# A change to a kernel

A Trainium2 kernel in raw Bass. Each change is traced through the code before it is run; then its result is given, and at the end why.

## The inputs

From the reference program:

~~~python
kernel_name = 'mk_lm_tower_d1_tok_ids1024_r4_bf1a18'
~~~

The reference program's inputs, by name, type and shape:

~~~text
x: int32 [4, 1024]
L0_tok_emb_table: float32 [50257, 256]
L0_attn_norm1_w: float32 [256]
L0_attn_norm1_b: float32 [256]
L0_attn_wq: float32 [256, 256]
L0_attn_bq: float32 [256]
L0_attn_wk: float32 [256, 256]
L0_attn_bk: float32 [256]
L0_attn_wv: float32 [256, 256]
L0_attn_bv: float32 [256]
L0_attn_wg: float32 [256, 256]
L0_attn_bg: float32 [256]
L0_attn_wo: float32 [256, 256]
L0_attn_bo: float32 [256]
L0_attn_gn_w: float32 [256]
L0_attn_gn_b: float32 [256]
L0_attn_norm2_w: float32 [256]
L0_attn_norm2_b: float32 [256]
L0_attn_w_in: float32 [256, 1364]
L0_attn_b_in: float32 [1364]
L0_attn_w_out: float32 [682, 256]
L0_attn_b_out: float32 [256]
L0_ffn_gate_w: float32 [256, 32]
L0_ffn_gate_b: float32 [32]
L0_ffn_w1: float32 [32, 256, 1024]
L0_ffn_b1: float32 [32, 1024]
L0_ffn_w2: float32 [32, 1024, 256]
L0_ffn_b2: float32 [32, 256]
~~~

## The kernel

This version passes the check below. Parts that the changes do not touch are left out, as marked.

~~~python
import concourse.bass as bass
from concourse import mybir
from contextlib import ExitStack
import numpy as np
f32 = mybir.dt.float32
f32r = mybir.dt.float32r
bf16 = mybir.dt.bfloat16
i32 = mybir.dt.int32
u32 = mybir.dt.uint32
ALU = mybir.AluOpType
ACT = mybir.ActivationFunctionType
AX = mybir.AxisListType
P = 128
B, S, D = 4, 1024, 256
T = B * S
KD = D // P
H, HD = 16, 16
J = 4
GT = J * P
G = T // GT
HID = 682
NH = -(-HID // P)
HW = [min(P, HID - n * P) for n in range(NH)]
E, F, C = 32, 1024, 308
MF = F // P
SP_ = 104
SJ = 3
CP = SP_ * SJ
ROW = D + 2
EPS = 1e-5
DUMP = CP
V_N1W, V_N1B, V_BQ, V_BK, V_BG, V_GNW, V_GNB, V_N2W, V_N2B = range(0, 18, 2)
V_BU = 18
V_BGL = V_BU + NH
V_ALL = V_BGL + NH
K_PE = 0
K_Q = K_PE + 8 * D
K_K = K_Q + KD * P
K_BD = K_K + KD * P
K_CAUSAL = K_BD + KD * P
K_ID = K_CAUSAL + P
K_STRICT = K_ID + P
K_IOTA = K_STRICT + P
K_TOK = K_IOTA + E
K_PAR = K_TOK + 8
K_ALL = K_PAR + 4
# ... lines 47 to 70 left out
def build(nc, idx, emb, consts, empty, vecs, rows, wq, wk, wv, wg, wo, w_in, w_out, gate_w, gate_b, w1, b1, w2, b2,
          out, xe):
    ctx = ExitStack()
    with ctx:
        place = [ctx]
        def sb(name, shape, dt=f32):
            return place[-1].enter_context(nc.sbuf_tensor(name, shape, dt))
        def sem(name):
            return ctx.enter_context(nc.semaphore(name))
# ... lines 80 to 83 left out
        B1 = sb("B1", [P, E, MF])
        B2 = sb("B2", [P, E, KD])
        W1 = sb("W1", [P, KD, F])
        W2 = sb("W2", [P, MF, D])
# ... lines 88 to 93 left out
        ones = sb("ones", [P, P], bf16)
        half = sb("half", [P, 64])
        euler = sb("euler", [P, J])
# ... lines 97 to 104 left out
        idxg = sb("idxg", [P, J], i32)
# ... lines 106 to 114 left out
        vz = sb("vz", [P, J, H * 4 * HD])
# ... lines 116 to 135 left out
        oacc = sb("oacc", [P, E], bf16)
# ... lines 137 to 163 left out
        bank = [ctx.enter_context(nc.psum_tensor(f"bank{n}", [P, 512], f32)) for n in range(8)]
        in_small, in_w, in_ffn, in_moe, in_empty = (sem(n) for n in ("in_small", "in_w", "in_ffn", "in_moe", "in_empty"))
        consts_set = sem("consts_set")
        strict_set = sem("strict_set")
        passed = sem("passed")
        slots_empty = sem("slots_empty")
        idx_in, emb_landed = sem("idx_in"), sem("emb_landed")
        h_set, stats_h, ve_h_set, va_h_set, r1_set, r2_set, a_set, an_set, abo_set = (
            sem(n) for n in ("h_set", "stats_h", "ve_h_set", "va_h_set", "r1_set", "r2_set", "a_set", "an_set", "abo_set"))
        xT_full, xT_taken = sem("xT_full"), sem("xT_taken")
        qk_full, qk_taken = sem("qk_full"), sem("qk_taken")
        gate_full, gate_taken = sem("gate_full"), sem("gate_taken")
        v_full, v_taken = sem("v_full"), sem("v_taken")
# ... lines 177 to 180 left out
        ret_full, ret_taken = sem("ret_full"), sem("ret_taken")
# ... lines 182 to 187 left out
        u_full, u_taken, g_full, prod_set = sem("u_full"), sem("u_taken"), sem("g_full"), sem("prod_set")
# ... lines 189 to 199 left out
        w1_in, w2_in = sem("w1_in"), sem("w2_in")
        w1h_set, w1l_set = sem("w1h_set"), sem("w1l_set")
        w2h_set, w2l_set = sem("w2h_set"), sem("w2l_set")
        meta_set = sem("meta_set")
        heh_set, hel_set = sem("heh_set"), sem("hel_set")
# ... lines 205 to 207 left out
        y_full, y_taken = sem("y_full"), sem("y_taken")
        yt_full, yt_taken = sem("yt_full"), sem("yt_taken")
        added = sem("added")
        block = ctx.enter_context(nc.Block())
        def wait(eng, s, n):
            if isinstance(n, int) and n <= 0:
                return
            eng.wait_ge(s, n)
        def wait_apart(eng, s, n):
            wait(eng, s, n)
            if not isinstance(n, int):
                eng.sem_inc(passed, 1)
        def own_columns(j, g, n):
            whole = vz[:, j, g * 256:g * 256 + 16]
            return bass.AP(whole.tensor, whole.offset, [list(whole.ap[0]), [256, n], [4 * HD + HD, 4], [1, HD]])
        def steps(eng, step):
            step(0, 0, True, False, True, 0)
            with eng.Fori(0, (G - 2) // 2) as i:
                for r in range(2):
                    step(i * 2 + (1 + r), (1 + r) % 2, True, True, True, i + r)
            step(G - 1, 1, True, True, False, G // 2 - 1)
            step(G, 0, False, True, False, G // 2)
        def experts(eng, part):
            part(0, 0, True, False, 1)
            part(1, 1, False, False, 1)
            with eng.Fori(0, (E - 4) // 2) as i:
                for r in range(2):
                    part(i * 2 + (2 + r), r, False, False, i + 2)
            part(E - 2, 0, False, False, E // 2)
            part(E - 1, 1, False, True, E // 2)
        @block.sync
        def _(sp):
            sp.dma_start(const[:, :], consts).then_inc(in_small, 16)
            sp.dma_start(vec[:, :], vecs).then_inc(in_small, 16)
            sp.dma_start(row[:, :, :], rows.partition_broadcast(P)).then_inc(in_small, 16)
            sp.dma_start(gb[:, :], gate_b.partition_broadcast(P)).then_inc(in_small, 16)
            sp.dma_start(Gw[:, :, :], gate_w.rearrange("(k p) n -> p k n", p=P)).then_inc(in_small, 16)
            for dst, src in ((Wq, wq), (Wk, wk), (Wg, wg), (Wv, wv), (Wo, wo)):
                sp.dma_start(dst[:, :, :], src.rearrange("(k p) n -> p k n", p=P)).then_inc(in_w, 16)
            sp.dma_start(Win[:, :, :], w_in.rearrange("(k p) n -> p k n", p=P)).then_inc(in_ffn, 16)
            full = HID // P
            sp.dma_start(Wout[:, 0:full, :], w_out[0:full * P, :].rearrange("(k p) n -> p k n", p=P)).then_inc(in_ffn, 16)
            sp.dma_start(Wout[0:HID - full * P, full, :], w_out[full * P:HID, :]).then_inc(in_ffn, 16)
            sp.dma_start(emptyrow, empty.rearrange("p j n -> p (j n)")).then_inc(in_empty, 16)
            sp.wait_ge(in_empty, 16)
            sp.dma_start(xe.rearrange("(e p j) n -> p e (j n)", e=E, p=SP_),
                         emptyrow.unsqueeze(1).to_broadcast([SP_, E, SJ * ROW])).then_inc(slots_empty, 16)
            sp.dma_start(out[T:T + DUMP, :].rearrange("(p j) d -> p (j d)", p=SP_), emptyrow[:, 0:SJ * D]).then_inc(slots_empty, 16)
            sp.dma_start(B1[:, :, :], b1).then_inc(in_moe, 16)
            sp.dma_start(B2[:, :, :], b2).then_inc(in_moe, 16)
            sp.dma_start(W1[:, :, :], w1[0]).then_inc(w1_in, 16)
            sp.dma_start(W2[:, :, :], w2[0]).then_inc(w2_in, 16)
            out_g = out[0:T, :].rearrange("(g j p) d -> g p j d", j=J, p=P)
            def step(s, par, first, second, ahead, seq):
                if second:
                    wait(sp, hf_set, 2 * s)
                    sp.dma_start(out_g[s - 1], hf[:, :, :]).then_inc(out_done, 16)
            steps(sp, step)
            sp.wait_ge(scattered, 16 * 2 * J * G)
            xe_e = xe.rearrange("(e p j) n -> e p j n", e=E, p=SP_)
            def part(e, b, first, last, n):
                if first:
                    sp.dma_start(xr[0][:, :, :], xe_e[0]).then_inc(xr_in[0], 16)
                if last:
                    return
                if not first:
                    wait(sp, xeT_full, KD * e)
                    wait(sp, meta_set, e)
                sp.dma_start(xr[1 - b][:, :, :], xe_e[e + 1]).then_inc(xr_in[1 - b], 16)
                wait(sp, w1l_set, KD * (e + 1))
                sp.dma_start(W1[:, :, :], w1[e + 1]).then_inc(w1_in, 16)
                wait(sp, w2l_set, KD * (e + 1))
                sp.dma_start(W2[:, :, :], w2[e + 1]).then_inc(w2_in, 16)
            experts(sp, part)
            sp.wait_ge(out_done, 16 * G)
        @block.gpsimd
        def _(pool):
            pool.memset(half[:, :], -0.5).then_inc(consts_set, 1)
            pool.memset(euler[:, :], float(np.e)).then_inc(consts_set, 1)
            pool.memset(ones[:, :], 1.0).then_inc(consts_set, 1)
            pool.memset(oacc[:, :], 0.0).then_inc(consts_set, 1)
            pool.memset(vz[:, :, :], 0.0).then_inc(consts_set, 1)
            pool.wait_ge(consts_set, 5)
            pool.wait_ge(in_small, 16 * 5)
            def gather(g):
                wait_apart(pool, h_set, g)
                pool.dma_start(idxg[:, :], idx[g]).then_inc(idx_in, 16)
                wait_apart(pool, idx_in, 16 * (g + 1))
                for j in range(J):
                    pool.indirect_dma_start(emb_in[:, j, :], None, emb,
                                            bass.IndirectOffsetOnAxis(ap=idxg[:, j:j + 1], axis=0)).then_inc(emb_landed, 16)
            def head(g, par):
                wait_apart(pool, emb_landed, 16 * J * (g + 1))
                pool.tensor_tensor(hres[par][:, :, :], emb_in[:, :, :], pe_tab[:, J * par:J * par + J, :],
                                   ALU.add).then_inc(h_set, 1)
            def head_roots(g, par):
                wait_apart(pool, stats_h, g + 1)
                pool.tensor_scalar(ve_h, mv_h[:, :, 1], EPS, None, ALU.add).then_inc(ve_h_set, 1)
                wait_apart(pool, ve_h_set, g + 1)
                pool.tensor_tensor(r1, ve_h, half[:, 0:J], ALU.pow).then_inc(r1_set, 1)
                wait_apart(pool, r1_set, g + 1)
                pool.tensor_tensor(va_h, r1, r1, ALU.mult).then_inc(va_h_set, 1)
                wait_apart(pool, va_h_set, 3 * g + 1)
                pool.tensor_tensor(va_h, va_h, mv_h[:, :, 1], ALU.mult).then_inc(va_h_set, 1)
                wait_apart(pool, va_h_set, 3 * g + 2)
                pool.tensor_scalar(va_h, va_h, EPS, None, ALU.add).then_inc(va_h_set, 1)
                wait_apart(pool, va_h_set, 3 * g + 3)
                pool.tensor_tensor(r2, va_h, half[:, 0:J], ALU.pow).then_inc(r2_set, 1)
            def a_plus_bo(g, par):
                wait_apart(pool, an_set, g + 1)
                pool.tensor_tensor(a[par][:, :, :], a[par][:, :, :],
                                   row[:, 1, :].unsqueeze(1).to_broadcast([P, J, D]), ALU.add).then_inc(abo_set, 1)
            gather(0)
            head(0, 0)
            head_roots(0, 0)
            a_plus_bo(0, 0)
            def step(s, par, first, second, ahead, seq):
                p = s - 1
                if ahead:
                    gather(s + 1)
                if second:
                    wait_apart(pool, wo_taken, 2 * s)
                    wait_apart(pool, out_done, 16 * p)
                    wait_apart(pool, xt_set, p)
                    pool.tensor_tensor(hf[:, :, :], hres[1 - par][:, :, :], a[1 - par][:, :, :], ALU.add).then_inc(hx_add, 1)
                    wait_apart(pool, hx_add, s)
                    pool.tensor_tensor(hf[:, :, :], hf[:, :, :], row[:, 2, :].unsqueeze(1).to_broadcast([P, J, D]),
                                       ALU.add).then_inc(hx_set, 1)
                if ahead:
                    head(s + 1, 1 - par)
                    head_roots(s + 1, 1 - par)
                if first:
                    for n in range(2):
                        if n == 1 and ahead:
                            a_plus_bo(s + 1, 1 - par)
                        wait_apart(pool, gvar_set, 2 * s + n + 1)
                        gv = gvar[:, 32 * n:32 * n + 32]
                        pool.tensor_scalar(gv, gv, 1.0 / HD, EPS, ALU.mult, ALU.add).then_inc(gve_set, 1)
                        wait_apart(pool, gve_set, 2 * s + n + 1)
                        pool.tensor_tensor(grst[:, 32 * n:32 * n + 32], gv, half[:, 0:32], ALU.pow).then_inc(grst_set, 1)
                if second:
                    wait_apart(pool, stats_3, s)
                    pool.tensor_scalar(ve_3, mv_3[:, :, 1], EPS, None, ALU.add).then_inc(ve_3_set, 1)
                    wait_apart(pool, ve_3_set, s)
                    pool.tensor_tensor(r_3, ve_3, half[:, 0:J], ALU.pow).then_inc(r_3_set, 1)
                    wait_apart(pool, dl_set, s)
                    pool.tensor_tensor(ed, euler[:, :], dl, ALU.pow).then_inc(ed_set, 1)
                if first:
                    wait_apart(pool, stats_2, s + 1)
                    pool.tensor_scalar(ve_2, mv_2[:, :, 1], EPS, None, ALU.add).then_inc(ve_2_set, 1)
                    wait_apart(pool, ve_2_set, s + 1)
                    pool.tensor_tensor(r_2, ve_2, half[:, 0:J], ALU.pow).then_inc(r_2_set, 1)
                if second:
                    pool.wait_ge(slots_empty, 32)
                    wait_apart(pool, slot_set, s)
                    wait_apart(pool, wt_set, s)
                    for j in range(J):
                        for k in range(2):
                            pool.indirect_dma_start(
                                xe, bass.IndirectOffsetOnAxis(ap=slot[:, 2 * j + k:2 * j + k + 1], axis=0),
                                pl[:, j, k, :], None, bounds_check=E * CP - 1, oob_is_err=False).then_inc(scattered, 16)
            steps(pool, step)
            def part(e, b, first, last, n):
                if first:
                    pool.wait_ge(out_done, 16 * G)
                wait_apart(pool, xr_in[b], 16 * n)
                wait_apart(pool, added, 16 * SJ * e)
                pool.tensor_copy(meta[b][:, :, :], xr[b][:, :, D:ROW]).then_inc(meta_set, 1)
                wait_apart(pool, meta_set, e + 1)
                wait_apart(pool, yt_taken, SJ * (e + 1))
                for j in range(SJ):
                    pool.indirect_dma_start(
                        out, bass.IndirectOffsetOnAxis(ap=meta[b][:, j, 0:1].bitcast(i32), axis=0),
                        yw[:, j, :], None, compute_op=ALU.add).then_inc(added, 16)
            experts(pool, part)
            pool.wait_ge(added, 16 * SJ * E)
        @block.scalar
        def _(act):
            act.wait_ge(in_small, 16 * 5)
            def vcol(n):
                return vec[:, n:n + 1]
            def normed(g, par):
                wait(act, a_set, g + 1)
                wait(act, r2_set, g + 1)
                for j in range(J):
                    last = act.activation(an[:, j, :], a[par][:, j, :], ACT.Copy, scale=r2[:, j:j + 1])
                last.then_inc(an_set, 1)
# ... lines 395 to 401 left out
            def step(s, par, first, second, ahead, seq):
                p = s - 1
                def u(j):
                    if not second:
                        return
                    wait(act, u_full, NH * p + j + 1)
                    wait(act, prod_set, NH * p + max(j - 1, 0))
                    w = HW[j]
                    act.activation(su[0:w, j % 2, :], bank[4][0:w, :], ACT.Silu,
                                   bias=vec[0:w, V_BU + j:V_BU + j + 1]).then_inc(u_taken, 1)
                def take_ret(c):
                    if not first:
                        return
                    wait(act, ret_full, J * s + c + 1)
                    if c == 0:
                        wait(act, gn_set, 2 * s)
                    act.activation(ret[:, c, :], bank[6][:, 0:D], ACT.Copy).then_inc(ret_taken, 1)
                def squares(n):
                    if not first:
                        return
                    wait(act, xc_set, 2 * s + n + 1)
                    wait(act, gvar_set, 2 * s + n)
                    act.activation(sq[:, :, :], ret[:, 2 * n:2 * n + 2, :], ACT.Square).then_inc(sq_set, 1)
# ... lines 425 to 444 left out
                take_ret(0)
                u(2)
                take_ret(1)
                u(3)
                squares(0)
                take_ret(2)
                u(4)
                take_ret(3)
                if ahead:
                    normed(s + 1, 1 - par)
                u(5)
                squares(1)
                if first:
                    for m in range(KD):
                        wait(act, gnT_full, KD * s + m + 1)
                        act.activation(gnT[:, m, :], bank[m][:, :], ACT.Identity,
                                       scale=vcol(V_GNW + m), bias=vcol(V_GNB + m)).then_inc(gnT_taken, 1)
                if second:
# ... lines 463 to 467 left out
            steps(act, step)
            act.wait_ge(in_moe, 32)
            def part(e, b, first, last, n):
                def xe_high(e):
                    for k in range(KD):
                        wait(act, xeT_full, KD * e + k + 1)
                        act.activation(xeh[:, k, :], bank[4 + k][:, 0:CP], ACT.Copy).then_inc(xeh_set, 1)
                def w1_high(e):
                    wait(act, w1_in, 16 * (e + 1))
                    wait(act, h1_full, MF * e)
                    for k in range(KD):
                        act.activation(W1h[:, k, :], W1[:, k, :], ACT.Copy).then_inc(w1h_set, 1)
                def w2_high(e, k):
                    if k == 0:
                        wait(act, w2_in, 16 * (e + 1))
                        wait(act, y_full, KD * e)
                    act.activation(W2h[:, 4 * k:4 * k + 4, :], W2[:, 4 * k:4 * k + 4, :], ACT.Copy).then_inc(w2h_set, 1)
                def weighted(e, b):
                    wait(act, added, 16 * SJ * e)
                    wait(act, meta_set, e + 1)
                    for j in range(SJ):
                        wait(act, yt_full, SJ * e + max(j + 1, 2))
                        act.activation(yw[:, j, :], bank[4 + j // 2][0:SP_, (j % 2) * D:(j % 2 + 1) * D], ACT.Copy,
                                       scale=meta[b][:, j, 1:2]).then_inc(yt_taken, 1)
                if first:
                    xe_high(0)
                    w1_high(0)
                for m in range(MF):
                    wait(act, h1_full, MF * e + m + 1)
                    wait(act, hel_set, MF * e + m - 1 if m > 1 or not first else 0)
                    act.activation(he[:, m % 2, :], bank[m % 4][:, 0:CP], ACT.Gelu,
                                   bias=B1_col(e, m)).then_inc(h1_taken, 1)
                    if m == 1 or m == 3:
                        w2_high(e, m // 2)
                    if m == 5 and not first:
                        weighted(e - 1, 1 - b)
                if not last:
                    xe_high(e + 1)
                    w1_high(e + 1)
                else:
                    weighted(e, b)
            def B1_col(e, m):
                return B1[:, :, :].rearrange("p e m -> p (e m)")[:, bass.ds(e * MF + m, 1)]
            experts(act, part)
        @block.vector
        def _(dve):
            dve.wait_ge(in_small, 16 * 5)
            dve.tensor_copy(strict[:, :], const[:, K_STRICT:K_IOTA]).then_inc(strict_set, 1)
            dve.tensor_copy(tokf[:, :], tok0).then_inc(strict_set, 1)
            dve.wait_ge(consts_set, 5)
            def stats(x, st, mv, done, n_bn):
                for j in range(J):
                    last = dve.bn_stats(st[:, j, :], x[:, j, :])
                last.then_inc(bn, 1)
                wait_apart(dve, bn, n_bn)
                for j in range(J):
                    last = dve.bn_aggr(mv[:, j, :], st[:, j, :])
                last.then_inc(done, 1)
            def bn_count(s, first, second, ahead, which):
                n = 1 + (3 * s - 1 if not (isinstance(s, int) and s == 0) else 0)
                if isinstance(s, int) and s == G:
                    n = 1 + 3 * s - 2
                order = [ahead, second, first]
                return n + sum(order[:which + 1])
            def head_stats(g, par, n_bn):
                wait(dve, h_set, g + 1)
                stats(hres[par], st_h, mv_h, stats_h, n_bn)
            def head_norm(g, par):
                wait(dve, r1_set, g + 1)
                wait(dve, hx_add, g - 1)
                for j in range(J):
                    last = dve.tensor_scalar(a[par][:, j, :], hres[par][:, j, :], mv_h[:, j, 0:1], r1[:, j:j + 1],
                                             ALU.subtract, ALU.mult)
                last.then_inc(a_set, 1)
            head_stats(0, 0, 1)
            head_norm(0, 0)
            def step(s, par, first, second, ahead, seq):
                p = s - 1
                def glu(j):
                    if not second:
                        return
                    w = HW[j]
                    wait(dve, g_full, NH * p + j + 1)
                    wait(dve, u_taken, NH * p + j + 1)
                    dve.scalar_tensor_tensor(prodT[0:w, j, :], bank[5][0:w, :], vec[0:w, V_BGL + j:V_BGL + j + 1],
                                             su[0:w, j % 2, :], ALU.add, ALU.mult).then_inc(prod_set, 1)
# ... lines 554 to 560 left out
                def next_state(c):
                    if not first:
                        return
                    wait(dve, kv_full, J * s + c + 1)
                    if par == 0 and c == 0:
                        dve.tensor_tensor(state[:, :], bank[7][:, 0:D], bd_tab, ALU.mult).then_inc(state_set, 1)
                        return
                    dve.tensor_tensor(stmp[:, :], bank[7][:, 0:D], state[:, :], ALU.add).then_inc(kv_added, 1)
                    dve.wait_ge(kv_added, seq * 7 + (4 * par + c))
                    dve.tensor_tensor(state[:, :], stmp[:, :], bd_tab, ALU.mult).then_inc(state_set, 1)
                def gn_mean(n):
                    if not first:
                        return
                    r4 = ret[:, 2 * n:2 * n + 2, :].rearrange("p j (h d) -> p (j h) d", h=H)
                    gs = gsum[:, 32 * n:32 * n + 32]
                    wait(dve, ret_taken, J * s + 2 * n + 2)
                    dve.tensor_reduce(gs, r4, AX.X, ALU.add).then_inc(gsum_set, 1)
                    wait(dve, gsum_set, 2 * s + n + 1)
                    dve.scalar_tensor_tensor(r4, gs.unsqueeze(2).to_broadcast([P, 32, HD]), -1.0 / HD, r4,
                                             ALU.mult, ALU.add).then_inc(xc_set, 1)
                def gn_var(n):
                    if not first:
                        return
                    wait(dve, sq_set, 2 * s + n + 1)
                    if n == 0:
                        wait(dve, grst_set, 2 * s)
                    dve.tensor_reduce(gvar[:, 32 * n:32 * n + 32],
                                      sq[:, :, :].rearrange("p j (h d) -> p (j h) d", h=H), AX.X, ALU.add).then_inc(gvar_set, 1)
# ... lines 589 to 613 left out
                next_state(1)
                mask(2)
                glu(3)
                gn_mean(0)
                next_state(2)
                mask(3)
                glu(4)
                gn_var(0)
                next_state(3)
                if ahead:
                    head_norm(s + 1, 1 - par)
                glu(5)
                gn_mean(1)
                gn_var(1)
                if second:
                    wait(dve, hx_set, s)
                    for i in range(2):
                        wait(dve, o_full, 2 * p + i + 1)
                        dve.tensor_tensor(hf[:, 2 * i:2 * i + 2, :], bank[4 + i][:, :].rearrange("p (j d) -> p j d", j=2),
                                          hf[:, 2 * i:2 * i + 2, :], ALU.add).then_inc(hf_set, 1)
# ... lines 634 to 650 left out
                if first:
                    for m in range(KD):
                        wait(dve, gnT_taken, KD * s + m + 1)
                        dve.tensor_tensor(gnT[:, m, :], gnT[:, m, :], gateT[:, m, :], ALU.mult).then_inc(gg_set, 1)
                def residual(i):
                    if not first:
                        return
                    wait(dve, abo_set, s + 1)
                    wait(dve, wo_full, 2 * s + i + 1)
                    dve.tensor_tensor(a[par][:, 2 * i:2 * i + 2, :], bank[2 + i][:, :].rearrange("p (j d) -> p j d", j=2),
                                      a[par][:, 2 * i:2 * i + 2, :], ALU.add).then_inc(wo_taken, 1)
                residual(0)
                if second:
                    wait(dve, lg_full, s)
                    dve.tensor_tensor(lgs[:, :, :], bank[4][:, 0:J * E].rearrange("p (j e) -> p j e", j=J),
                                      gb[:, :].unsqueeze(1).to_broadcast([P, J, E]), ALU.add).then_inc(lg_taken, 1)
                    wait_apart(dve, lg_taken, s)
                    for j in range(J):
# ... lines 669 to 678 left out
                    dve.tensor_tensor(oh[:, :, :], iota.unsqueeze(1).to_broadcast([P, J * 2, E]),
                                      idf[:, :, :].rearrange("p j k -> p (j k)").unsqueeze(2).to_broadcast([P, J * 2, E]),
                                      ALU.is_equal).then_inc(oh_set, 1)
                    wait(dve, oh_set, s)
                    o4 = oh[:, :, :].rearrange("p (j k) e -> p j k e", k=2)
                    dve.tensor_tensor(osum[:, :, :], o4[:, :, 0, :], o4[:, :, 1, :], ALU.add).then_inc(osum_set, 1)
                residual(1)
                if first:
                    wait(dve, wo_taken, 2 * s + 2)
                    stats(a[par], st_2, mv_2, stats_2, bn_count(s, first, second, ahead, 2))
                if second:
                    wait(dve, ed_set, s)
                    dve.tensor_scalar(den, ed, 1.0, None, ALU.add).then_inc(route, 1)
                    dve.wait_ge(route, 7 * p + 2)
                    dve.reciprocal(wt1, den).then_inc(route, 1)
# ... lines 694 to 706 left out
                    dve.wait_ge(route, 7 * p + 5)
                    dve.tensor_tensor(oacc[:, :], oacc[:, :], osg[:, :], ALU.add).then_inc(oacc_set, 1)
                    dve.scalar_tensor_tensor(slf, idf[:, :, :].rearrange("p j k -> p (j k)"), float(CP), pos,
                                             ALU.mult, ALU.add).then_inc(route, 1)
                    dve.tensor_scalar(over, pos, float(C), 1e6, ALU.is_ge, ALU.mult).then_inc(route, 1)
                    dve.wait_ge(route, 7 * p + 7)
                    dve.tensor_tensor(slot[:, :], slf, over, ALU.add).then_inc(slot_set, 1)
# ... lines 714 to 720 left out
            def part(e, b, first, last, n):
                def xe_low(e):
                    for k in range(KD):
                        wait(dve, xeh_set, KD * e + k + 1)
                        dve.tensor_tensor(xel[:, k, :], bank[4 + k][:, 0:CP], xeh[:, k, :].bitcast(f32),
                                          ALU.subtract).then_inc(xel_set, 1)
                def w1_low(e):
                    for k in range(KD):
                        wait(dve, w1h_set, KD * e + k + 1)
                        dve.tensor_tensor(W1l[:, k, :], W1[:, k, :], W1h[:, k, :].bitcast(f32),
                                          ALU.subtract).then_inc(w1l_set, 1)
                def w2_low(e, k):
                    wait(dve, w2h_set, KD * e + k + 1)
                    t = slice(4 * k, 4 * k + 4)
                    dve.tensor_tensor(W2l[:, t, :], W2[:, t, :], W2h[:, t, :].bitcast(f32), ALU.subtract).then_inc(w2l_set, 1)
                if first:
                    xe_low(0)
                    w1_low(0)
                for m in range(MF):
                    wait(dve, h1_taken, MF * e + m + 1)
                    dve.tensor_copy(heh[:, m, :], he[:, m % 2, :]).then_inc(heh_set, 1)
                    wait(dve, heh_set, MF * e + m + 1)
                    dve.tensor_tensor(hel[:, m, :], he[:, m % 2, :], heh[:, m, :].bitcast(f32), ALU.subtract).then_inc(hel_set, 1)
                    if m == 2 or m == 4:
                        w2_low(e, m // 2 - 1)
                if not last:
                    xe_low(e + 1)
                    w1_low(e + 1)
                for k in range(KD):
                    wait(dve, y_full, KD * e + k + 1)
                    if k == 0:
                        wait(dve, yt_full, SJ * e)
                    dve.tensor_scalar(yT[:, k, :], bank[6 + k][:, 0:CP],
                                      B2[:, :, :].rearrange("p e k -> p (e k)")[:, bass.ds(e * KD + k, 1)], None,
                                      ALU.add).then_inc(y_taken, 1)
            dve.wait_ge(in_moe, 32)
            experts(dve, part)
        @block.tensor
        def _(pe):
            pe.wait_ge(in_small, 16 * 5)
            pe.wait_ge(strict_set, 2)
            pe.wait_ge(consts_set, 5)
            def mm(o, l, r, start, stop, loose=False):
                return pe.matmul(o, l, r, start=start, stop=stop, skip_group_check=loose)
            def xT(g):
                wait(pe, an_set, g + 1)
                wait(pe, ret_taken, J * g)
                wait(pe, state_set, J * g)
# ... lines 769 to 774 left out
            def step(s, par, first, second, ahead, seq):
                p = s - 1
                def glu(j):
                    if not second:
                        return
                    w = HW[j]
                    if j == 0:
                        wait(pe, x2T_taken, KD * s)
                        if first:
                            wait(pe, gate_taken, KD * (s + 1))
                        else:
                            wait(pe, lg_taken, p)
                            wait(pe, cnt_taken, p)
                    wait(pe, u_taken, NH * p + j)
                    for k in range(KD):
                        last = mm(bank[4][0:w, :], Win[:, k, j * P:j * P + w], x2T[:, k, :], k == 0, k == KD - 1)
                    last.then_inc(u_full, 1)
                    wait(pe, prod_set, NH * p + j)
                    for k in range(KD):
                        last = mm(bank[5][0:w, :], Win[:, k, HID + j * P:HID + j * P + w], x2T[:, k, :], k == 0, k == KD - 1)
                    last.then_inc(g_full, 1)
# ... lines 796 to 808 left out
                def chunk(c):
                    t = slice(c * P, (c + 1) * P)
                    empty_state = par == 0 and c == 0
                    if c > 0:
                        wait(pe, ret_taken, J * s + c)
                    if not empty_state:
                        wait(pe, state_set, J * s + c)
                        for m in range(KD):
                            mm(bank[6][:, m * P:(m + 1) * P], qT[:, m, t], state[:, m * P:(m + 1) * P], m == 0, False, True)
                    for m in range(KD):
                        last = mm(bank[7][:, m * P:(m + 1) * P], ktok[:, c, m * P:(m + 1) * P], own_columns(c, 2 * m, 2),
                                  True, True)
                    last.then_inc(kv_full, 1)
                    for q in range(4):
                        wait(pe, sc_masked, 16 * s + 4 * c + q + 1)
                        for n in range(4):
                            h = 4 * q + n
                            last = mm(bank[6][:, h // 4 * 64:h // 4 * 64 + 64], sm[:, q, n, :], vz[:, c, h * 64:h * 64 + 64],
                                      empty_state and q == 0 and n == 0, q == 3 and n == 3, True)
                        if q == 3:
                            last.then_inc(ret_full, 1)
                        if c < J - 1:
                            score(c + 1, q)
# ... lines 832 to 877 left out
                        score(0, q)
                    if second:
                        wait(pe, x2T_taken, KD * s)
                    wait(pe, kt_taken, 2 * (s + 1))
                    wait(pe, v_taken, 2 * (s + 1))
                for c in range(J):
                    glu(c + 1)
                    if first:
                        chunk(c)
                glu(NH - 1)
                if second:
                    wait(pe, prod_set, NH * s)
                    for i in range(2):
                        for jj in range(2):
                            j = 2 * i + jj
                            for n in range(NH):
                                w = HW[n]
                                last = mm(bank[4 + i][:, jj * D:(jj + 1) * D], prodT[0:w, n, j * P:(j + 1) * P],
                                          Wout[0:w, n, :], n == 0, n == NH - 1)
                        last.then_inc(o_full, 1)
                if first:
                    wait(pe, gn_set, 2 * (s + 1))
                    wait(pe, sc_masked, 16 * (s + 1))
                    for m in range(KD):
# ... lines 902 to 911 left out
                if ahead:
                    xT(s + 1)
                def out_proj(i):
                    if not first:
                        return
                    wait(pe, gg_set, KD * (s + 1))
                    for jj in range(2):
                        j = 2 * i + jj
                        for m in range(KD):
                            last = mm(bank[2 + i][:, jj * D:(jj + 1) * D], gnT[:, m, j * P:(j + 1) * P], Wo[:, m, :],
                                      m == 0, m == KD - 1)
                    last.then_inc(wo_full, 1)
                out_proj(0)
                if second:
                    wait(pe, xtT_taken, KD * s)
                    for j in range(J):
                        for k in range(KD):
                            last = mm(bank[4][:, j * E:(j + 1) * E], xtT[:, k, j * P:(j + 1) * P], Gw[:, k, :], k == 0, k == KD - 1)
                    last.then_inc(lg_full, 1)
                out_proj(1)
                if second:
                    wait(pe, osum_set, s)
                    wait(pe, oacc_set, p)
                    for j in range(J):
                        o = bank[5][:, j * E:(j + 1) * E]
                        mm(o, strict[:, :], osum[:, j, :], True, False)
                        for i in range(j):
                            mm(o, ones[:, :], osum[:, i, :], False, False)
                        last = mm(o, ones[:, :], oacc[:, :], False, True)
                    last.then_inc(cnt_full, 1)
            def chunk(c):
                chunk(c).then_inc(ret_full, 1)
            steps(pe, step)
            def part(e, b, first, last, n):
                def to_features(e, b, n):
                    wait(pe, xr_in[b], 16 * n)
                    wait(pe, yt_taken, SJ * (e - 1) if not first or e else 0)
                    for k in range(KD):
                        for j in range(SJ):
                            ins = pe.transpose(bank[4 + k][:, j * SP_:(j + 1) * SP_], xr[b][:, j, k * P:(k + 1) * P],
                                               const[0:SP_, K_ID:K_ID + SP_])
                        ins.then_inc(xeT_full, 1)
                def to_tokens(e):
                    wait(pe, y_taken, KD * (e + 1))
                    wait(pe, xel_set, KD * (e + 2) if not last or not same(e) else KD * E)
                    for j in range(SJ):
                        for k in range(KD):
                            ins = pe.transpose(bank[4 + j // 2][0:SP_, (j % 2) * D + k * P:(j % 2) * D + (k + 1) * P],
                                               yT[:, k, j * SP_:(j + 1) * SP_], ident)
                        ins.then_inc(yt_full, 1)
                def same(x):
                    return isinstance(x, int) and x == E - 1
                def product(o, high, low, n, steps):
                    for k in range(steps):
                        n(k)
                        (ah, bh), (al, bl) = high(k), low(k)
                        for t, (x, y) in enumerate(((ah, bh), (ah, bl), (al, bh))):
                            ins = mm(o, x, y, k == 0 and t == 0, k == steps - 1 and t == 2)
                    return ins
                if first:
                    to_features(0, 0, 1)
                wait(pe, w1l_set, KD * (e + 1))
                wait(pe, xel_set, KD * (e + 1))
                for m in range(MF):
                    wait(pe, h1_taken, MF * e + m - 3 if m > 3 or not first else 0)
                    t = slice(m * P, (m + 1) * P)
                    product(bank[m % 4][:, 0:CP], lambda k: (W1h[:, k, t], xeh[:, k, :]),
                            lambda k: (W1l[:, k, t], xel[:, k, :]), lambda k: None, KD).then_inc(h1_full, 1)
                    if m == 3 and not first:
                        to_tokens(e - 1)
                if not last:
                    to_features(e + 1, 1 - b, n if b == 0 else n + 1)
                wait(pe, w2l_set, KD * (e + 1))
                for k in range(KD):
                    t = slice(k * P, (k + 1) * P)
                    wait(pe, y_taken, KD * e)
                    product(bank[6 + k][:, 0:CP], lambda m: (W2h[:, m, t], heh[:, m, :]),
                            lambda m: (W2l[:, m, t], hel[:, m, :]),
                            lambda m: wait(pe, hel_set, MF * e + m + 1) if k == 0 else None, MF).then_inc(y_full, 1)
                if last:
                    to_tokens(e)
            experts(pe, part)
def kernel(**x):
    import concourse.bacc as _bacc
    from concourse.bass_utils import run_bass_kernel_spmd as _run
    def get(name):
        return np.asarray(x[name])
# ... lines 999 to 1001 left out
    A, M = "L0_attn_", "L0_ffn_"
# ... lines 1003 to 1021 left out
    args = [nc.dram_tensor(n, v.shape, mybir.dt.from_np(v.dtype), kind="ExternalInput").ap() for n, v in arrays.items()]
    out = nc.dram_tensor("out", [T + DUMP, D], f32, kind="ExternalOutput").ap()
    xe = nc.dram_tensor("xe", [E * CP, ROW], f32, kind="Internal").ap()
# ... lines 1025 to 1028 left out
~~~

## The check

Each version is built for the chip and then run in the instruction-level simulator with its race detector on. The run must end, and the outputs must be finite and agree with the reference within bounds. A version can fail by a data race, a semaphore race, a deadlock, NaN or inf, wrong values, a read of memory that it has not written, or a refusal by the build. The simulator fills memory that was never written with NaN and refuses most reads of bytes that still belong to an earlier tile.

## Change 1, to the kernel above

~~~diff
--- before.py
+++ after.py
@@ -167,7 +167,7 @@
         strict_set = sem("strict_set")
         passed = sem("passed")
         slots_empty = sem("slots_empty")
-        idx_in, emb_landed = sem("idx_in"), sem("emb_landed")
+        first_idx_in, idx_in, emb_landed = sem("first_idx_in"), sem("idx_in"), sem("emb_landed")
         h_set, stats_h, ve_h_set, va_h_set, r1_set, r2_set, a_set, an_set, abo_set = (
             sem(n) for n in ("h_set", "stats_h", "ve_h_set", "va_h_set", "r1_set", "r2_set", "a_set", "an_set", "abo_set"))
         xT_full, xT_taken = sem("xT_full"), sem("xT_taken")
@@ -222,9 +222,11 @@
             return bass.AP(whole.tensor, whole.offset, [list(whole.ap[0]), [256, n], [4 * HD + HD, 4], [1, HD]])
         def steps(eng, step):
             step(0, 0, True, False, True, 0)
-            with eng.Fori(0, (G - 2) // 2) as i:
+            step(1, 1, True, True, True, 0)
+            with eng.Fori(0, (G - 4) // 2) as i:
                 for r in range(2):
-                    step(i * 2 + (1 + r), (1 + r) % 2, True, True, True, i + r)
+                    step(i * 2 + (2 + r), r, True, True, True, i + 1)
+            step(G - 2, 0, True, True, True, G // 2 - 1)
             step(G - 1, 1, True, True, False, G // 2 - 1)
             step(G, 0, False, True, False, G // 2)
         def experts(eng, part):
@@ -237,6 +239,7 @@
             part(E - 1, 1, False, True, E // 2)
         @block.sync
         def _(sp):
+            sp.dma_start(idxg[:, :], idx[0]).then_inc(first_idx_in, 16)
             sp.dma_start(const[:, :], consts).then_inc(in_small, 16)
             sp.dma_start(vec[:, :], vecs).then_inc(in_small, 16)
             sp.dma_start(row[:, :, :], rows.partition_broadcast(P)).then_inc(in_small, 16)
@@ -249,14 +252,15 @@
             sp.dma_start(Wout[:, 0:full, :], w_out[0:full * P, :].rearrange("(k p) n -> p k n", p=P)).then_inc(in_ffn, 16)
             sp.dma_start(Wout[0:HID - full * P, full, :], w_out[full * P:HID, :]).then_inc(in_ffn, 16)
             sp.dma_start(emptyrow, empty.rearrange("p j n -> p (j n)")).then_inc(in_empty, 16)
+            sp.dma_start(B1[:, :, :], b1).then_inc(in_moe, 16)
+            sp.dma_start(B2[:, :, :], b2).then_inc(in_moe, 16)
+            sp.dma_start(W1[:, :, :], w1[0]).then_inc(w1_in, 16)
+            sp.dma_start(W2[:, :, :], w2[0]).then_inc(w2_in, 16)
+            sp.wait_ge(emb_landed, 16 * J)
             sp.wait_ge(in_empty, 16)
             sp.dma_start(xe.rearrange("(e p j) n -> p e (j n)", e=E, p=SP_),
                          emptyrow.unsqueeze(1).to_broadcast([SP_, E, SJ * ROW])).then_inc(slots_empty, 16)
             sp.dma_start(out[T:T + DUMP, :].rearrange("(p j) d -> p (j d)", p=SP_), emptyrow[:, 0:SJ * D]).then_inc(slots_empty, 16)
-            sp.dma_start(B1[:, :, :], b1).then_inc(in_moe, 16)
-            sp.dma_start(B2[:, :, :], b2).then_inc(in_moe, 16)
-            sp.dma_start(W1[:, :, :], w1[0]).then_inc(w1_in, 16)
-            sp.dma_start(W2[:, :, :], w2[0]).then_inc(w2_in, 16)
             out_g = out[0:T, :].rearrange("(g j p) d -> g p j d", j=J, p=P)
             def step(s, par, first, second, ahead, seq):
                 if second:
@@ -282,17 +286,13 @@
             sp.wait_ge(out_done, 16 * G)
         @block.gpsimd
         def _(pool):
-            pool.memset(half[:, :], -0.5).then_inc(consts_set, 1)
-            pool.memset(euler[:, :], float(np.e)).then_inc(consts_set, 1)
-            pool.memset(ones[:, :], 1.0).then_inc(consts_set, 1)
-            pool.memset(oacc[:, :], 0.0).then_inc(consts_set, 1)
-            pool.memset(vz[:, :, :], 0.0).then_inc(consts_set, 1)
-            pool.wait_ge(consts_set, 5)
-            pool.wait_ge(in_small, 16 * 5)
             def gather(g):
                 wait_apart(pool, h_set, g)
-                pool.dma_start(idxg[:, :], idx[g]).then_inc(idx_in, 16)
-                wait_apart(pool, idx_in, 16 * (g + 1))
+                if not (isinstance(g, int) and g == 0):
+                    pool.dma_start(idxg[:, :], idx[g]).then_inc(idx_in, 16)
+                    wait_apart(pool, idx_in, 16 * g)
+                else:
+                    pool.wait_ge(first_idx_in, 16)
                 for j in range(J):
                     pool.indirect_dma_start(emb_in[:, j, :], None, emb,
                                             bass.IndirectOffsetOnAxis(ap=idxg[:, j:j + 1], axis=0)).then_inc(emb_landed, 16)
@@ -318,6 +318,12 @@
                 pool.tensor_tensor(a[par][:, :, :], a[par][:, :, :],
                                    row[:, 1, :].unsqueeze(1).to_broadcast([P, J, D]), ALU.add).then_inc(abo_set, 1)
             gather(0)
+            pool.memset(half[:, :], -0.5).then_inc(consts_set, 1)
+            pool.memset(euler[:, :], float(np.e)).then_inc(consts_set, 1)
+            pool.memset(ones[:, :], 1.0).then_inc(consts_set, 1)
+            pool.memset(oacc[:, :], 0.0).then_inc(consts_set, 1)
+            pool.wait_ge(consts_set, 4)
+            pool.wait_ge(in_small, 16 * 5)
             head(0, 0)
             head_roots(0, 0)
             a_plus_bo(0, 0)
@@ -338,13 +344,13 @@
                     head_roots(s + 1, 1 - par)
                 if first:
                     for n in range(2):
-                        if n == 1 and ahead:
-                            a_plus_bo(s + 1, 1 - par)
                         wait_apart(pool, gvar_set, 2 * s + n + 1)
                         gv = gvar[:, 32 * n:32 * n + 32]
                         pool.tensor_scalar(gv, gv, 1.0 / HD, EPS, ALU.mult, ALU.add).then_inc(gve_set, 1)
                         wait_apart(pool, gve_set, 2 * s + n + 1)
                         pool.tensor_tensor(grst[:, 32 * n:32 * n + 32], gv, half[:, 0:32], ALU.pow).then_inc(grst_set, 1)
+                if ahead:
+                    a_plus_bo(s + 1, 1 - par)
                 if second:
                     wait_apart(pool, stats_3, s)
                     pool.tensor_scalar(ve_3, mv_3[:, :, 1], EPS, None, ALU.add).then_inc(ve_3_set, 1)
@@ -448,12 +454,12 @@
                 u(3)
                 squares(0)
                 take_ret(2)
+                take_ret(3)
+                squares(1)
                 u(4)
-                take_ret(3)
+                u(5)
                 if ahead:
                     normed(s + 1, 1 - par)
-                u(5)
-                squares(1)
                 if first:
                     for m in range(KD):
                         wait(act, gnT_full, KD * s + m + 1)
@@ -490,20 +496,20 @@
                         act.activation(yw[:, j, :], bank[4 + j // 2][0:SP_, (j % 2) * D:(j % 2 + 1) * D], ACT.Copy,
                                        scale=meta[b][:, j, 1:2]).then_inc(yt_taken, 1)
                 if first:
+                    w1_high(0)
                     xe_high(0)
-                    w1_high(0)
                 for m in range(MF):
                     wait(act, h1_full, MF * e + m + 1)
                     wait(act, hel_set, MF * e + m - 1 if m > 1 or not first else 0)
                     act.activation(he[:, m % 2, :], bank[m % 4][:, 0:CP], ACT.Gelu,
                                    bias=B1_col(e, m)).then_inc(h1_taken, 1)
-                    if m == 1 or m == 3:
+                    if m == 0 or m == 2:
                         w2_high(e, m // 2)
-                    if m == 5 and not first:
+                    if m == 4 and not first:
                         weighted(e - 1, 1 - b)
                 if not last:
+                    w1_high(e + 1)
                     xe_high(e + 1)
-                    w1_high(e + 1)
                 else:
                     weighted(e, b)
             def B1_col(e, m):
@@ -511,10 +517,11 @@
             experts(act, part)
         @block.vector
         def _(dve):
+            dve.memset(vz[:, :, :], 0.0).then_inc(strict_set, 1)
             dve.wait_ge(in_small, 16 * 5)
             dve.tensor_copy(strict[:, :], const[:, K_STRICT:K_IOTA]).then_inc(strict_set, 1)
             dve.tensor_copy(tokf[:, :], tok0).then_inc(strict_set, 1)
-            dve.wait_ge(consts_set, 5)
+            dve.wait_ge(consts_set, 4)
             def stats(x, st, mv, done, n_bn):
                 for j in range(J):
                     last = dve.bn_stats(st[:, j, :], x[:, j, :])
@@ -617,14 +624,14 @@
                 gn_mean(0)
                 next_state(2)
                 mask(3)
-                glu(4)
                 gn_var(0)
                 next_state(3)
+                gn_mean(1)
+                gn_var(1)
+                glu(4)
                 if ahead:
                     head_norm(s + 1, 1 - par)
                 glu(5)
-                gn_mean(1)
-                gn_var(1)
                 if second:
                     wait(dve, hx_set, s)
                     for i in range(2):
@@ -659,7 +666,6 @@
                     wait(dve, wo_full, 2 * s + i + 1)
                     dve.tensor_tensor(a[par][:, 2 * i:2 * i + 2, :], bank[2 + i][:, :].rearrange("p (j d) -> p j d", j=2),
                                       a[par][:, 2 * i:2 * i + 2, :], ALU.add).then_inc(wo_taken, 1)
-                residual(0)
                 if second:
                     wait(dve, lg_full, s)
                     dve.tensor_tensor(lgs[:, :, :], bank[4][:, 0:J * E].rearrange("p (j e) -> p j e", j=J),
@@ -682,6 +688,7 @@
                     wait(dve, oh_set, s)
                     o4 = oh[:, :, :].rearrange("p (j k) e -> p j k e", k=2)
                     dve.tensor_tensor(osum[:, :, :], o4[:, :, 0, :], o4[:, :, 1, :], ALU.add).then_inc(osum_set, 1)
+                residual(0)
                 residual(1)
                 if first:
                     wait(dve, wo_taken, 2 * s + 2)
@@ -734,19 +741,20 @@
                     t = slice(4 * k, 4 * k + 4)
                     dve.tensor_tensor(W2l[:, t, :], W2[:, t, :], W2h[:, t, :].bitcast(f32), ALU.subtract).then_inc(w2l_set, 1)
                 if first:
+                    w1_low(0)
                     xe_low(0)
-                    w1_low(0)
                 for m in range(MF):
                     wait(dve, h1_taken, MF * e + m + 1)
                     dve.tensor_copy(heh[:, m, :], he[:, m % 2, :]).then_inc(heh_set, 1)
                     wait(dve, heh_set, MF * e + m + 1)
                     dve.tensor_tensor(hel[:, m, :], he[:, m % 2, :], heh[:, m, :].bitcast(f32), ALU.subtract).then_inc(hel_set, 1)
-                    if m == 2 or m == 4:
-                        w2_low(e, m // 2 - 1)
+                    if m == 1 or m == 3:
+                        w2_low(e, m // 2)
                 if not last:
-                    xe_low(e + 1)
                     w1_low(e + 1)
                 for k in range(KD):
+                    if k == 1 and not last:
+                        xe_low(e + 1)
                     wait(dve, y_full, KD * e + k + 1)
                     if k == 0:
                         wait(dve, yt_full, SJ * e)
@@ -758,8 +766,8 @@
         @block.tensor
         def _(pe):
             pe.wait_ge(in_small, 16 * 5)
-            pe.wait_ge(strict_set, 2)
-            pe.wait_ge(consts_set, 5)
+            pe.wait_ge(strict_set, 3)
+            pe.wait_ge(consts_set, 4)
             def mm(o, l, r, start, stop, loose=False):
                 return pe.matmul(o, l, r, start=start, stop=stop, skip_group_check=loose)
             def xT(g):
@@ -881,17 +889,21 @@
                     wait(pe, kt_taken, 2 * (s + 1))
                     wait(pe, v_taken, 2 * (s + 1))
                 for c in range(J):
-                    glu(c + 1)
+                    if c < J - 1:
+                        glu(c + 1)
                     if first:
                         chunk(c)
+                glu(NH - 2)
                 glu(NH - 1)
                 if second:
-                    wait(pe, prod_set, NH * s)
+                    wait(pe, u_taken, NH * s)
                     for i in range(2):
                         for jj in range(2):
                             j = 2 * i + jj
                             for n in range(NH):
                                 w = HW[n]
+                                if j == 0:
+                                    wait(pe, prod_set, NH * p + max(n + 1, NH - 1))
                                 last = mm(bank[4 + i][:, jj * D:(jj + 1) * D], prodT[0:w, n, j * P:(j + 1) * P],
                                           Wout[0:w, n, :], n == 0, n == NH - 1)
                         last.then_inc(o_full, 1)
@@ -921,13 +933,13 @@
                             last = mm(bank[2 + i][:, jj * D:(jj + 1) * D], gnT[:, m, j * P:(j + 1) * P], Wo[:, m, :],
                                       m == 0, m == KD - 1)
                     last.then_inc(wo_full, 1)
-                out_proj(0)
                 if second:
                     wait(pe, xtT_taken, KD * s)
                     for j in range(J):
                         for k in range(KD):
                             last = mm(bank[4][:, j * E:(j + 1) * E], xtT[:, k, j * P:(j + 1) * P], Gw[:, k, :], k == 0, k == KD - 1)
                     last.then_inc(lg_full, 1)
+                out_proj(0)
                 out_proj(1)
                 if second:
                     wait(pe, osum_set, s)
@@ -939,8 +951,6 @@
                             mm(o, ones[:, :], osum[:, i, :], False, False)
                         last = mm(o, ones[:, :], oacc[:, :], False, True)
                     last.then_inc(cnt_full, 1)
-            def chunk(c):
-                chunk(c).then_inc(ret_full, 1)
             steps(pe, step)
             def part(e, b, first, last, n):
                 def to_features(e, b, n):
@@ -979,15 +989,17 @@
                             lambda k: (W1l[:, k, t], xel[:, k, :]), lambda k: None, KD).then_inc(h1_full, 1)
                     if m == 3 and not first:
                         to_tokens(e - 1)
-                if not last:
-                    to_features(e + 1, 1 - b, n if b == 0 else n + 1)
-                wait(pe, w2l_set, KD * (e + 1))
+                def second_operands(m):
+                    wait(pe, w2l_set, KD * e + m // 4 + 1)
+                    wait(pe, hel_set, MF * e + m + 1)
                 for k in range(KD):
+                    if k == 1 and not last:
+                        to_features(e + 1, 1 - b, n if b == 0 else n + 1)
                     t = slice(k * P, (k + 1) * P)
                     wait(pe, y_taken, KD * e)
                     product(bank[6 + k][:, 0:CP], lambda m: (W2h[:, m, t], heh[:, m, :]),
                             lambda m: (W2l[:, m, t], hel[:, m, :]),
-                            lambda m: wait(pe, hel_set, MF * e + m + 1) if k == 0 else None, MF).then_inc(y_full, 1)
+                            second_operands if k == 0 else lambda m: None, MF).then_inc(y_full, 1)
                 if last:
                     to_tokens(e)
             experts(pe, part)
~~~

### Trace

1. The hunks in order:
- `first_idx_in` is a new semaphore.
- `steps` peels s=1 and s=6 out of the loop.
- SP loads `idxg` first, issues B1/B2/W1/W2 earlier, and waits `emb_landed` 64 before the empty-slot fills.
- Pool issues gather(0) before its memsets. The vz memset goes to DVE, so `consts_set` totals 4 and `strict_set` 3.
- `a_plus_bo` follows both gvar halves.
- ACT moves take_ret(3) and squares(1) ahead of u(4), u(5) and normed.
- ACT experts: w1_high precedes xe_high, w2_high runs at m=0/2, weighted at m=4.
- DVE: gn_mean(1)/gn_var(1) come earlier, glu(4) and residual(0) later. In experts, w1_low comes first, w2_low at m=1/3, xe_low between k=0 and k=1.
- PE: glu(4) follows chunk(3), the output product has finer waits, logits precede out_proj(0), to_features sits between y products, and `second_operands` is new.

2. Loop peeling. G = 4096/512 = 8. The loop has (8-4)//2 = 2 trips: s=2,3 with seq 1, then s=4,5 with seq 2. The peeled steps are s=1 with seq 0, s=6 and s=7 with seq 3, s=8 with seq 4. The old loop gave s=1 seq 0, s=2 and s=3 seq 1, s=6 seq 3, so seq = s//2 both ways. The count `seq * 7 + (4 * par + c)` at s=1, c=0 is 4, after three increments at s=0. `bn_count` starts at 3 for s=1, which matches the opening call plus two at step 0. Counts agree.

3. Gather. SP writes `idxg` with `first_idx_in` +16, and Pool waits 16 before the indirect DMAs. gather(1) waits `h_set` 1, which follows `emb_landed` 64, so the old indices are consumed before `idx[1]` lands. It then waits `idx_in` 16*1, matching one counted load. Can SP's `emb_landed` 64 be met by mixed increments? gather(1) is issued only after Pool has itself seen 64, so only the first four DMAs can satisfy it. For gather(0) Pool needs nothing from SP beyond its first DMA, so there is no cycle.

4. Constants. Four Pool memsets remain and all printed waits say 4. DVE increments `strict_set` three times and PE waits 3. vz is fp32 in SBUF, legal for a DVE memset. The copies into vz are in left-out lines, but `v_full` comes from PE, which has passed `strict_set` 3. The own_columns reads on PE are covered directly. `half` and `euler` are read on Pool after `consts_set` 4.

5. Empty fills. `emptyrow` is read after `in_empty`, and the scatter still waits `slots_empty` 32. B1/B2/W1/W2 were already issued without waiting for the fills to complete, so their new place removes no completion wait other than `in_empty`. Where `emptyrow` lies is left out; had it shared bytes with W1, the earlier order would already have raced with the fill's read.

6. Middle step, s=2, p=1. PE runs glu(3), chunk(2), chunk(3), glu(4), glu(5). Does squares(1) placed before u(4) starve anything? squares(1) waits `xc_set` 2s+2 from gn_mean(1). DVE reaches that after glu(3), gn_mean(0), mask(3), gn_var(0), next_state(3). glu(3) needs u(3), which ACT runs earlier. gn_var(0) needs squares(0), also earlier. next_state(3) needs chunk(3), which needs take_ret(2), state 4s+3 and mask(3). None of these needs u(4). PE glu(4) then waits `u_taken` 6p+4 and `prod_set` 6p+4, both met. u(5) waits `u_full` 6p+6. PE's second half of glu(5) waits `prod_set` 6p+5, which DVE's glu(4) supplies before head_norm. The chain runs forward.

7. su, sq and gvar. u(4) writes su[0] after `prod_set` 6p+3, so product 2 has read it. u(5) waits 6p+4, covering product 3. squares(1) overwrites sq after `gvar_set` 2s+1, so gn_var(0) has read it. gn_var(0) keeps its `grst_set` 2s wait, and gn_var(1) follows it on DVE.

8. a_plus_bo. Pool finishes both gvar halves, then waits `an_set` s+2. ACT's normed(s+1) needs `a_set` s+2 (DVE head_norm) and `r2_set` s+2 (Pool, already issued). head_norm waits `hx_add` s, earlier on Pool. Neither needs the r_3 work queued behind a_plus_bo. The in-place add still follows ACT's read through `an_set`.

9. Output product, p=1: `u_taken` 12 proves ACT is finished with bank 4. At j=0, n=0..4 wait `prod_set` 11 and n=5 waits 12. Could DVE still be reading PSUM at n=0? It may read bank 5 for product 5, while PE writes bank 4. Bank 5 is written only at i=1, after 12. The PSUM rule of the Trainium skill forbids two engines in the same bank and quadrant at once; different banks are clean. prodT row n is complete at each wait.

10. Logits before out_proj(0). Losing the earlier `gg_set` wait could expose bank 4 while DVE adds o into hf. The logits wait `xtT_taken` KD*s, whose chain starts from that hf; the lines between are partly left out. At s=8 out_proj was absent before too, and only this wait remained. DVE passes gg, then waits `lg_full`, which no longer needs wo. residual(0) and residual(1) follow osum, and PE's out_proj needs only `gg_set`. stats_2 still follows `wo_taken` 2s+2, so no loop of waits forms.

11. Experts, e=1. ACT m=0 runs w2_high after `y_full` 2, so both products of expert 0 have read W2h. DVE m=1 needs `w2h_set` 3, already issued; m=3 needs 4, issued at ACT m=2. `second_operands` waits w2l 3 for m=0..3 and 4 for m=4..7, matching the four-row halves. k=1 needs no repeat, being later on PE. SP reloads W2 after `w2l_set` 4, so both readers of W2 are done.

12. Features. PE runs y product k=0, to_features(2), then product k=1. to_features waits `yt_taken` 3, from weighted(0), which ACT runs at m=4 after PE's to_tokens(0) at m=3. ACT does w1_high(2), then xe_high(2); DVE does w1_low(2), yT[0], xe_low(2), yT[1]. xe_low needs only to_features, which precedes product k=1, so DVE does not block it. xeh is overwritten after `xeT_full`, queued behind all h1 matmuls of that expert; the Trainium skill's TensorE page has matmuls completing in program order. W1(2) needs `meta_set` 1 and `w1l_set` 4, both earlier. yT keeps the `yt_full` 3 wait.

13. Ends. At e=31 no features are fetched, and to_tokens(30) waits xel 64 = KD*E. to_tokens(31) and weighted(31) close the run. At e=0 weighted is skipped.

14. Early w1_high(0). ACT formerly wrote W1h only after xe_high(0), which followed all scatters through `scattered`, xr_in and `xeT_full`. It now needs only `w1_in` 16, `h1_full` 0 and `in_moe` 32, so it may run while step 8's routing and scatter are live. Does W1h share bytes with pl, xtT or slot? `place[-1]` permits scoped allocations, and the declarations are left out. Nothing printed shows such sharing, so this stays a risk.

15. Parsing: `second_operands if k == 0 else lambda m: None, MF` passes a callable, then MF. The removed outer `chunk` was unused, since step defines its own.

16. Every printed count, bank reuse and wait chain closes. The riskiest new access is the early W1h/W1l write; its inputs are closed by `wait(act, w1_in, 16 * (e + 1))`, while its placement is unseen. If a fault appears it would most likely be a data race there. The forecast is a pass.

Verdict before the run: it passes the check (chance of passing: 72 in 100).

### Result

The version passed the check.

## Why change 1 passed

A near version failed with a semaphore race:

~~~text
SemaphoreRace: Pool (I-208) waits for semaphore $105 consts_set >= 4, which can be met by DVE (I-1846) (incremented it to 1), Pool (I-202) (incremented it to 2), Pool (I-203) (incremented it to 3), Pool (I-204) (incremented it to 4) and also by Pool (I-202) (incremented it to 2), Pool (I-203) (incremented it to 3), Pool (I-204) (incremented it to 4), Pool (I-205) (incremented it to 5): on hardware the wait may pass after either.
~~~

From that version to this one:

~~~diff
--- before.py
+++ after.py
@@ -168,5 +168,5 @@
         passed = sem("passed")
         slots_empty = sem("slots_empty")
-        idx_in, emb_landed = sem("idx_in"), sem("emb_landed")
+        first_idx_in, idx_in, emb_landed = sem("first_idx_in"), sem("idx_in"), sem("emb_landed")
         h_set, stats_h, ve_h_set, va_h_set, r1_set, r2_set, a_set, an_set, abo_set = (
             sem(n) for n in ("h_set", "stats_h", "ve_h_set", "va_h_set", "r1_set", "r2_set", "a_set", "an_set", "abo_set"))
@@ -240,5 +240,5 @@
         @block.sync
         def _(sp):
-            sp.dma_start(idxg[:, :], idx[0]).then_inc(idx_in, 16)
+            sp.dma_start(idxg[:, :], idx[0]).then_inc(first_idx_in, 16)
             sp.dma_start(const[:, :], consts).then_inc(in_small, 16)
             sp.dma_start(vec[:, :], vecs).then_inc(in_small, 16)
@@ -291,5 +291,7 @@
                 if not (isinstance(g, int) and g == 0):
                     pool.dma_start(idxg[:, :], idx[g]).then_inc(idx_in, 16)
-                wait_apart(pool, idx_in, 16 * (g + 1))
+                    wait_apart(pool, idx_in, 16 * g)
+                else:
+                    pool.wait_ge(first_idx_in, 16)
                 for j in range(J):
                     pool.indirect_dma_start(emb_in[:, j, :], None, emb,
@@ -516,9 +518,9 @@
         @block.vector
         def _(dve):
-            dve.memset(vz[:, :, :], 0.0).then_inc(consts_set, 1)
+            dve.memset(vz[:, :, :], 0.0).then_inc(strict_set, 1)
             dve.wait_ge(in_small, 16 * 5)
             dve.tensor_copy(strict[:, :], const[:, K_STRICT:K_IOTA]).then_inc(strict_set, 1)
             dve.tensor_copy(tokf[:, :], tok0).then_inc(strict_set, 1)
-            dve.wait_ge(consts_set, 5)
+            dve.wait_ge(consts_set, 4)
             def stats(x, st, mv, done, n_bn):
                 for j in range(J):
@@ -765,6 +767,6 @@
         def _(pe):
             pe.wait_ge(in_small, 16 * 5)
-            pe.wait_ge(strict_set, 2)
-            pe.wait_ge(consts_set, 5)
+            pe.wait_ge(strict_set, 3)
+            pe.wait_ge(consts_set, 4)
             def mm(o, l, r, start, stop, loose=False):
                 return pe.matmul(o, l, r, start=start, stop=stop, skip_group_check=loose)
@@ -895,4 +897,5 @@
                 glu(NH - 1)
                 if second:
+                    wait(pe, u_taken, NH * s)
                     for i in range(2):
                         for jj in range(2):
~~~

The easiest place to break was the moved `vz` memset, because a second engine could have counted on a semaphore whose wait is sized for Pool's memsets alone. In the near version DVE's memset carried `.then_inc(consts_set, 1)`, while Pool kept `pool.wait_ge(consts_set, 4)` after its four memsets. That made five increments from two engines. The message shows the wait at 4 being met by DVE I-1846 plus Pool I-202 to I-204, or by I-202 to I-205 reaching 5. On the first path I-205, likely the `oacc` memset by code order, need not have finished.

The passing line is `dve.memset(vz[:, :, :], 0.0).then_inc(strict_set, 1)`. `consts_set` now gets exactly four increments, all from Pool, so 4 can only mean all four. `strict_set` gets three, all from DVE, and its only printed wait is PE's `pe.wait_ge(strict_set, 3)`. The rule comes from the message: a wait must not be satisfiable by different increments.

The near version also lacked `wait(pe, u_taken, NH * s)`. Without it, PE at `prod_set` NH * p + 5 could likely write bank 4 while ACT's u(5) still reads it. It also counted the first index load on `idx_in`. The printed message names neither; their failure is not run. The pass is a simulator result and settles nothing about the chip.

The trace in hindsight. Step 4 decided it: "Four Pool memsets remain and all printed waits say 4", with step 1 recording that vz now counts on `strict_set`; it did not spell out that a mixed count would be the hazard. Step 9 rightly closed bank 4 with `u_taken` 12.

Step 12 is false in "xe_low needs only to_features": it waits `xeh_set`, which ACT raises in xe_high(2) after w1_high(2), so `w1_in` 48 and `h1_full` 16 are needed too. At e=1 neither depends on product k=1 (the `h1_full` 16 matmul is earlier on PE, and the W1 load behind `w1_in` 48 waits on nothing from that product), so the conclusion stands.

Steps 5, 10 and 14 leaned on left-out lines (`emptyrow`, the lines before `xtT_taken`, W1h's placement). The pass settles these for the simulator: no race was reported.

To carry over. When an initialising memset moves to another engine, recount who increments each semaphore it touched: a wait for fewer than the total, with an increment from a second engine that is ordered neither after the wait nor after the increments it counts, can be met by different sets. Give the moved write a semaphore incremented by its own engine and raise that semaphore's waits.
